# A change to a kernel

A Trainium2 kernel in raw Bass. Each change is traced through the code before it is run; then its result is given, and at the end why.

## The inputs

From the reference program:

~~~python
kernel_name = 'mk_adaln_attn_ffn_d1_seqx_r4_7770c5'
~~~

The reference program's inputs, by name, type and shape:

~~~text
x: float32 [2, 1024, 256]
fside_Bx2_0: float32 [2, 2]
condB_angle: float32 [2]
condB_zX: float32 [2]
condB_zY: float32 [2]
condB_zR: float32 [2]
L0_attn_WQ: float32 [256, 256]
L0_attn_bQ: float32 [256]
L0_attn_WK: float32 [256, 256]
L0_attn_bK: float32 [256]
L0_attn_WV: float32 [256, 256]
L0_attn_bV: float32 [256]
L0_attn_WO: float32 [16, 256]
L0_attn_bO: float32 [256]
L0_ffn_W_router: float32 [256, 8]
L0_ffn_b_router: float32 [8]
L0_ffn_W1: float32 [8, 256, 1024]
L0_ffn_b1: float32 [8, 1024]
L0_ffn_W2: float32 [8, 1024, 256]
L0_ffn_b2: float32 [8, 256]
~~~

## The kernel

This version passes the check below. Parts that the changes do not touch are left out, as marked.

~~~python
from contextlib import ExitStack
import concourse.bass as bass
import numpy as np
from concourse import mybir
ALU = mybir.AluOpType
ACT = mybir.ActivationFunctionType
AX_X = mybir.AxisListType.X
F32 = mybir.dt.float32
BF16 = mybir.dt.bfloat16
I32 = mybir.dt.int32
P = 128
NB, S, D = 2, 1024, 256
H, DH = 16, 16
E, FF = 8, 1024
SB = S // P
NBLK = NB * SB
DC = D // P
# ... lines 18 to 28 left out
PADW = 400
# ... lines 30 to 32 left out
KX = (D - 1) / S
KY = (S - 1) / D
SLOT_TILES = 2 * NB * S // P + E - 1
REGION = NB * S
HG = 4
NG = H // HG
# ... lines 39 to 47 stand in the diff
PART_SLOTS = 4
PROJ_BATCH = QK_CHUNKS + SB // 2
PROJECTION_WORDS = NB * S // P * H * (DH + 1) + 2 * 512 + PART_SLOTS * 3 * 256
ARENA = 37632
NEG = -1.0e30
CONST_PARTS = [("sheared", JB), ("row", SB), ("identity", P), ("mask_qk", P), ("mask_kq", P), ("before", P),
               ("lap_mid", P), ("lap_first", P), ("lap_last", P), ("lap_prev", P), ("lap_next", P),
               ("experts", E), ("tiles", SLOT_TILES), ("column", D), ("ones", P)]
CONST_AT, CONST_W = {}, 0
# ... lines 57 to 59 left out
def constants():
# ... lines 61 to 63 left out
    first, last = second.copy(), second.copy()
    first[1, 0] = 2
# ... lines 66 to 68 left out
    part = {
# ... lines 70 to 82 left out
class Steps:
    def __init__(self, eng, sem, base=0, hold=None):
        self.eng, self.sem, self.base, self.n = eng, sem, base, 0
        self.hold = hold or eng.wait_ge
    def mark(self, ins):
        ins.then_inc(self.sem, 1)
        self.n += 1
    def wait(self):
        self.hold(self.sem, self.base + self.n)
    def do(self, ins):
        self.mark(ins)
        self.wait()
def build(nc, x, shift, angle, zx, zy, zr, wq, bq, wk, bk, wv, bv, wo, bo, wr, br, w1, b1, w2, b2, consts, out):
    ctx = ExitStack()
    with ctx:
        def sb(name, shape, dt=F32):
            return ctx.enter_context(nc.sbuf_tensor(name, shape, dt))
        def sem(name):
            return ctx.enter_context(nc.semaphore(name))
        def dram(name, shape, dt=F32):
            return nc.dram_tensor(name, shape, dt, kind="Internal").ap()
# ... lines 104 to 113 left out
        def const(name):
            at, width = CONST_AT[name]
            return cst[:, at:at + width]
        ident = const("identity")
# ... lines 118 to 134 left out
        x1 = sb("x1", [P, NBLK, D])
# ... lines 136 to 139 left out
        ident_b = sb("ident_b", [P, P], BF16)
        mask_qk = sb("mask_qk", [P, P], BF16)
        mask_kq = sb("mask_kq", [P, P], BF16)
# ... lines 143 to 163 left out
        arena = sb("arena", [P, ARENA])
        def region(first=0):
            at = [first]
            def tile(shape, dt=F32):
                n = int(np.prod(shape))
                words = n if dt != BF16 else (n + 1) // 2
                flat = arena[:, at[0]:at[0] + words]
                at[0] += words
                assert at[0] <= ARENA, at[0]
                if dt != F32:
                    flat = flat.bitcast(dt)
                names = [f"a{i}" for i in range(len(shape))]
                if len(shape) == 1:
                    return flat
                return flat.rearrange(f"p ({' '.join(names)}) -> p {' '.join(names)}",
                                      **{n_: k for n_, k in zip(names, shape)})
            return tile
# ... lines 181 to 194 left out
        tile = region(ARENA - PROJECTION_WORDS)
        v_all = tile([NB, SB, H, DH + 1])
        resid = [tile([512]) for u in range(2)]
# ... lines 198 to 214 stand in the diff
        w1_all = tile([E, DC, FF])
        x_tile = tile([D])
        x_t = tile([DC, P])
# ... lines 218 to 225 left out
        psum = ctx.enter_context(nc.psum_tensor("psum", [P, 8, 512], F32))
        banks = [psum[:, i] for i in range(8)]
# ... lines 228 to 258 left out
        stack_in = sem("stack_in")
        v_ready = sem("v_ready")
        v_group_ready = sem("v_group_ready")
        scored = sem("scored")
        exp_done = sem("exp_done")
        pv_done = sem("pv_done")
        max_scored = sem("max_scored")
        max_read = sem("max_read")
        max_steps = sem("max_steps")
        neg_ready = sem("neg_ready")
        neg_parted = sem("neg_parted")
        neg_in = sem("neg_in")
        o_read = sem("o_read")
        z_turned = sem("z_turned")
        o_normed = sem("o_normed")
        x1_ready = sem("x1_ready")
        norm_steps = sem("norm_steps")
# ... lines 276 to 305 left out
        def warp_stages(eng):
# ... lines 307 to 315 left out
            with eng.Fori(0, SB // 4) as it:
                for i in range(2):
                    n = JB + 1 + i
                    yield "strip", 1, it * 2 + (i + 1), it * 2 + n, n % 2, it + n // 2
                    yield "taps", 0, it * 2 + i
            yield "project", 0
            with eng.Fori(SB // 2, SB) as it:
                yield "taps", 1, it
                yield "maxima", 0, it - SB // 2
# ... lines 325 to 382 stand in the diff
                for j in range(QK_CHUNKS):
                    kind, c, half = j // (2 * DC), j // 2 % DC, j % 2
                    sp.wait_ge(parts_ready, b * QK_CHUNKS + j + 1)
                    u = j % PART_SLOTS
                    sp.dma_start(qk_parts[kind, :, b * D + c * P:b * D + (c + 1) * P, half * 512:(half + 1) * 512]
# ... lines 388 to 390 left out
            def load_stack(n, g):
                if not isinstance(n, int) or n:
                    sp.wait_ge(stack_in, n * STACK_IN)
                for i, pair in enumerate(PRODUCTS):
                    for kind in range(2):
                        sp.dma_start(
                            stacks[i * DH:(i + 1) * DH, bass.ds(g, 1), kind].squeeze(1),
                            qk_parts[kind, pair[kind], bass.ds(n * (HG * DH), HG * DH)]
                            .rearrange("(h d) s -> d h s", h=HG)).then_inc(stack_in, 16)
# ... lines 400 to 403 left out
            for b in range(NB):
                sp.dma_start(padded_v[b, PAD_Y:PAD_Y + S, PAD_X:PAD_X + D], x[b]).then_inc(padded_done, 16)
# ... lines 406 to 417 left out
            for stage, b, *at in warp_stages(sp):
                if stage == "strip":
                    q, n, u, turn = at
# ... lines 421 to 439 left out
            def clear_pairs(part):
                rows = E * REGION // NG
# ... lines 442 to 444 left out
            def load_w1(e):
                sp.dma_start(w1_all[:, bass.ds(e, 1)].squeeze(1),
                             w1[bass.ds(e, 1)].squeeze(0).rearrange("(c p) f -> p c f", p=P)).then_inc(experts_in, 16)
            def load_w2(e):
                sp.dma_start(w2_all[:, e], w2[e].rearrange("(c p) d -> p c d", p=P)).then_inc(experts_in, 16)
# ... lines 450 to 474 stand in the diff
            for e in range(E - 4):
                load_w2(e)
            sp.wait_ge(slots_ready, NB)
# ... lines 478 to 480 left out
            def load_tile(t):
                sp.wait_ge(x_turned, t + 1)
                row = sp.value_load(tile_row[0:1, bass.ds(t, 1)], min_val=0, max_val=E * REGION - P)
                sp.dma_start(x_tile, pairs_x[bass.ds(row, P), :]).then_inc(x_in, 16)
            def load_home(t):
# ... lines 486 to 488 left out
                sp.dma_start(home_col[:], pair_home[bass.ds(row, P), :]).then_inc(home_in, 16)
# ... lines 490 to 512 left out
        def pool_hold(semaphore, value):
            nc.gpsimd.wait_ge(semaphore, value)
            nc.gpsimd.sem_inc(pool_held, 1)
# ... lines 516 to 567 left out
        def _(pool):
# ... lines 569 to 572 left out
            for stage, b, *at in warp_stages(pool):
                if stage == "strip":
                    q, n, u, turn = at
# ... lines 576 to 581 left out
                elif stage == "taps":
                    pair, = at
# ... lines 584 to 607 left out
                    with pool.If(beyond > 0):
                        for u in range(2):
                            steep_block(pool, b, pair * 2 + u, u, it)
            pool.wait_ge(xwT_done, NBLK + 2)
            g_ = nc.gpsimd
            g_.memset(v_group, 0.0).then_inc(v_cleared, 1)
            pool.wait_ge(v_cleared, 2)
            g_.memset(stacks[KROWS:KROWS + 3, :, 1], 1.0).then_inc(v_cleared, 1)
# ... lines 616 to 625 stand in the diff
                    for k in range(2):
                        g_.indirect_dma_start(pairs_x, bass.IndirectOffsetOnAxis(ap=x_index[:, k, i:i + 1], axis=0),
                                              du[:, i], None).then_inc(scattered, 16)
                for i in range(b * SB, (b + 1) * SB):
                    for k in range(2):
                        g_.indirect_dma_start(pair_home, bass.IndirectOffsetOnAxis(ap=x_index[:, k, i:i + 1], axis=0),
# ... lines 632 to 636 left out
            pool.wait_ge(pairs_cleared, 16 * (NG + 1))
# ... lines 638 to 645 left out
        def _(act):
# ... lines 647 to 657 left out
            act.dma_start(wo_rows[0:DH], wo).then_inc(weights_in, 16)
            act.dma_start(wo_rows[DH:DH + 1], bo.unsqueeze(0)).then_inc(weights_in, 16)
            act.dma_start(x1[:].rearrange("p (b i) d -> p b i d", b=NB),
                          x.rearrange("b (i p) d -> p b i d", p=P)).then_inc(weights_in, 16)
            for stage, b, *at in warp_stages(act):
                if stage == "strip":
                    q, n, u, turn = at
                    act.wait_ge(strip_stored[u], turn * 48 + 48)
                    for g in range(3):
                        k, half = g // 2, g % 2
# ... lines 668 to 672 left out
                elif stage == "taps":
                    pair, = at
                    steps = Steps(act, act_hats, pair * 4)
                    for u in range(2):
                        blk = pair * 2 + u
                        act.wait_ge(taps_landed[u], pair * 160 + 160)
# ... lines 679 to 688 left out
                        for ax in range(2):
                            h = hats[u][:, ax]
                            ins = nc.scalar.activation(h[:, 1], h[:, 3], ACT.Relu, bias=const("ones")[:, 0:1],
                                                       scale=-1.0)
                        ins.then_inc(hats_ready, 1)
                    for u in range(2):
                        blk = pair * 2 + u
                        act.wait_ge(warp_turned, blk + 1)
                        nc.scalar.activation(xwT[:, :, bass.ds(blk * P, P)],
                                             banks[6 + u][:, 0:D].rearrange("p (c q) -> p c q", c=DC),
                                             ACT.Copy).then_inc(xwT_done, 1)
                elif stage == "project":
                    act.wait_ge(weights_in, 16 * N_WEIGHTS)
                    for j in range(QK_CHUNKS):
                        kind, c, n = j // (2 * DC), j // 2 % DC, b * QK_CHUNKS + j
                        act.wait_ge(projected, b * PROJ_BATCH + j + 1)
                        if n >= PART_SLOTS:
# ... lines 706 to 741 stand in the diff
            def hidden(t):
                act.wait_ge(h_turned, t + 1)
                e = act.value_load(tile_expert[0:1, bass.ds(t, 1)], min_val=0, max_val=E - 1)
                for f in range(FC):
                    ins = nc.scalar.activation(hidden_t[:, f], banks[3 + f // 4][:, (f % 4) * P:(f % 4 + 1) * P],
# ... lines 747 to 752 left out
        def _(pe):
            pe.wait_ge(consts_in, 48)
            t_ = nc.tensor
            def chunk(bank, g, h, r):
                qb, kc, keys = chunk_of(r)
                head = bass.ds(h, 1)
                diagonal = qb // 4 == kc
                ins = t_.matmul(bank[:, 0:keys],
                                stacks[0:KROWS, bass.ds(g, 1), 0, head, qb * P:(qb + 1) * P].squeeze(1).squeeze(1),
                                stacks[0:KROWS, bass.ds(g, 1), 1, head, kc * 512:kc * 512 + keys].squeeze(1).squeeze(1),
                                start=True, stop=not diagonal)
                if diagonal:
                    at_ = qb * P - kc * 512
                    ins = t_.matmul(bank[:, at_:at_ + P], ident_b[:], mask_qk[:], start=False, stop=True)
                return ins
            def project_qk(bank, b, j):
                kind, c, half = j // (2 * DC), j // 2 % DC, j % 2
# ... lines 770 to 781 left out
            for stage, b, *at in warp_stages(pe):
                if stage == "strip":
                    q, n, u, turn = at
                    pe.wait_ge(band_landed[u], turn * 16 + 16)
                    for g in range(6):
                        k, half = g // 2, g % 2
# ... lines 788 to 792 left out
                        for r in range(4):
                            at_ = (4 * half + r) * PADW + x0
# ... lines 795 to 805 left out
                elif stage == "maxima":
                    h, = at
                    pe.wait_ge(stack_in, STACK_IN)
                    pe.wait_ge(masks_set, 3)
                    for r in range(CHUNKS // HG):
                        pe.wait_ge(max_read, h * (CHUNKS // HG) + (2 if r < 6 else r - 3))
                        chunk(banks[r % 6], 0, h, r).then_inc(max_scored, 1)
                elif stage == "project":
# ... lines 814 to 817 left out
                    if b:
                        pe.wait_ge(max_read, CHUNKS + 2)
                    for j in range(QK_CHUNKS):
                        project_qk(banks[j], b, j).then_inc(projected, 1)
                    for j in range(SB // 2):
                        pe.wait_ge(proj_read, b * QK_CHUNKS + j + 1)
                        project_v(banks[j], b, j).then_inc(projected, 1)
                    pe.wait_ge(proj_read, (b + 1) * QK_CHUNKS)
# ... lines 826 to 855 stand in the diff
                                        start=True, stop=True)
                elif what == "lap":
                    if last:
                        read("attend", min(i + 1, SB // 2 - 1))
# ... lines 860 to 869 left out
                elif what == "turn_du":
                    read("lap", i)
                    for m in range(2 * DC):
                        r, c = m // DC, m % DC
                        rows = du[:, b * SB + 2 * i + r]
# ... lines 875 to 881 left out
                elif what == "rank":
                    pe.wait_ge(chosen_ready, b + 1)
                    own = chosen[:, b * SB * E:(b + 1) * SB * E]
                    t_.matmul(bank[:, 0:SB * E], const("before"), own, start=True, stop=True)
                    ins = t_.matmul(bank[:, SB * E:2 * SB * E], const("ones"), own, start=True, stop=True)
# ... lines 887 to 943 stand in the diff
                    ins = t_.transpose(banks[2][:, c * P:(c + 1) * P], x_tile[:, c * P:(c + 1) * P], ident)
                ins.then_inc(x_turned, 1)
# ... lines 946 to 981 left out
            last = SLOT_TILES - 1
# ... lines 983 to 987 left out
        def _(dve):
# ... lines 989 to 1066 left out
            def rows_of(b):
# ... lines 1068 to 1101 left out
                dve.sem_inc(index_ready, 1)
# ... lines 1103 to 1117 left out
            dve.sem_inc(strips_turned, 12)
            dve.sem_inc(index_ready, 1)
            dve.sem_inc(strip_act, 3)
            dve.sem_inc(strip_dve, 3)
# ... lines 1122 to 1135 stand in the diff
            def what_it_leaves(b, j):
                kind, c, n = j // (2 * DC), j // 2 % DC, b * QK_CHUNKS + j
                dve.wait_ge(first_parts, n + 1)
# ... lines 1139 to 1150 left out
            def largest(bank, h, r):
                qb, kc, keys = chunk_of(r)
                return v.reduce_max(max_parts[:, kc, bass.ds(h * SB + qb, 1)], bank[:, 0:keys], AX_X)
            steps.do(v.memset(max_parts, -3.0e38))
            for stage, b, *at in warp_stages(dve):
                if stage == "strip":
                    q, n, u, turn = at
                    dve.wait_ge(strip_stored[u], turn * 48 + 48)
                    for g in range(3, 6):
                        k, half = g // 2, g % 2
                        w = XBLOCKS[k][1]
                        dve.wait_ge(strips_turned, n * 6 + g + 13)
                        v.tensor_copy(strip[u][0:w, k, 4 * half:4 * half + 4],
                                      banks[g][0:w, :].rearrange("p (r q) -> p r q", r=4)).then_inc(strip_dve, 1)
# ... lines 1165 to 1175 left out
                elif stage == "taps":
                    pair, = at
                    st = Steps(dve, warp_dve, pair * 10)
# ... lines 1179 to 1190 left out
                elif stage == "maxima":
                    h, = at
                    for r in range(CHUNKS // HG):
                        dve.wait_ge(max_scored, h * (CHUNKS // HG) + r + 1)
                        largest(banks[r % 6], h, r).then_inc(max_read, 1)
                elif stage == "project":
# ... lines 1197 to 1216 left out
                    dve.sem_inc(v_ready, 1)
            dve.wait_ge(xwT_done, NBLK + 2)
            steps.do(v.memset(z, 0.0))
            dve.wait_ge(max_read, CHUNKS + 2)
            lg, hot_1, hot_2, cand, both, pos = (rt[:, i] for i in range(6))
# ... lines 1222 to 1240 stand in the diff
                    v.tensor_copy(nr, bank[0:HG * SB, 0:P]).then_inc(max_read, 1)
                    dve.wait_ge(max_read, use + 3)
                    if not isinstance(n, int) or n:
                        dve.wait_ge(neg_in, n * 48)
                    st.do(v.tensor_copy(parts_[:, 0], nr))
                    st.do(v.tensor_tensor(nr, nr, parts_[:, 0], ALU.subtract))
# ... lines 1247 to 1272 stand in the diff
                        dve.sem_inc(x1_ready, SB)
                elif what == "lap":
                    rows = du[:, b * SB + 2 * i:b * SB + 2 * i + 2]
                    v.scalar_tensor_tensor(out=rows, in0=bank.rearrange("p (i d) -> p i d", i=2),
                                           scalar=z_cols[:, 1, b:b + 1], in1=rows, op0=ALU.mult,
                                           op1=ALU.add).then_inc(max_read, 1)
                elif what == "turn_du":
                    v.tensor_copy(du_t[i % 2].rearrange("p r c q -> p (r c q)"), bank).then_inc(max_read, 1)
                elif what == "logits":
                    v.tensor_tensor(lg[:, b * SB + 2 * i:b * SB + 2 * i + 2],
                                    bank[:, 0:2 * E].rearrange("p (i e) -> p i e", e=E),
                                    br_row[:].unsqueeze(1).broadcast_to([P, 2, E]), ALU.add).then_inc(max_read, 1)
                    if i == SB // 2 - 1:
                        dve.wait_ge(max_read, use + 3)
                        choose(b)
                elif what == "rank":
                    place(b, bank)
                    dve.sem_inc(max_read, 1)
                    dve.sem_inc(slots_ready, 1)
                elif what == "turn_b1":
                    v.tensor_copy(b1_cols.rearrange("p e f -> p (e f)"), bank[:, 0:E * FC]).then_inc(max_read, 1)
# ... lines 1294 to 1302 left out
            def choose(b):
# ... lines 1304 to 1319 left out
                dve.sem_inc(chosen_ready, 1)
            def place(b, bank):
# ... lines 1322 to 1324 left out
                before, cand_, idx_ = cand[:, own], cand[:, own], route[:, 6, own]
# ... lines 1326 to 1329 left out
                steps.do(v.tensor_tensor(pos[:, own], rank, before, ALU.add))
                stt(both[:, own], const("experts").unsqueeze(1).broadcast_to([P, SB, E]), float(REGION), pos[:, own],
                    ALU.mult, ALU.add)
                for k, hot in enumerate((hot_1, hot_2)):
                    tt(cand_, hot[:, own], both[:, own], ALU.mult)
# ... lines 1335 to 1349 stand in the diff
            ts(ex[:, 0], ex[:, 0], float(P - 1), ALU.add, 1.0 / P, ALU.mult)
            floor(ex[:, 1], ex[:, 0], ex_i[:], ex[:, 2])
            steps.do(v.tensor_copy(ex[:, 3], ex[:, 1]))
            for e in range(1, E):
                tt(ex[:, 3, e:e + 1], ex[:, 3, e - 1:e], ex[:, 3, e:e + 1], ALU.add)
            dve.wait_ge(pairs_cleared, 16 * (NG + 1))
# ... lines 1356 to 1367 left out
            dve.sem_inc(tiles_ready, 1)
# ... lines 1369 to 1373 left out
            def x_out(t):
                dve.wait_ge(x_turned, t + 2)
                v.tensor_copy(x_t, banks[2][:, 0:D].rearrange("p (c q) -> p c q", c=DC)).then_inc(x_t_ready, 1)
            def h_out(t):
                dve.wait_ge(h_made, t + 1)
                v.tensor_copy(h_tile.rearrange("p (a q) -> p a q", a=2), psum[:, 0:2]).then_inc(h_ready, 1)
# ... lines 1380 to 1408 left out
def kernel(**inputs):
# ... lines 1410 to 1413 left out
    for name in _INS:
        a = np.ascontiguousarray(inputs[name])
        arrays[name] = a
        args.append(nc.dram_tensor(name, a.shape, mybir.dt.from_np(a.dtype), kind="ExternalInput").ap())
    arrays["constants"] = constants()
    args.append(nc.dram_tensor("constants", arrays["constants"].shape, F32, kind="ExternalInput").ap())
    args.append(nc.dram_tensor("result", (NB, S, D), F32, kind="ExternalOutput").ap())
# ... lines 1421 to 1423 left out
~~~

## The check

Each version is built for the chip and then run in the instruction-level simulator with its race detector on. The run must end, and the outputs must be finite and agree with the reference within bounds. A version can fail by a data race, a semaphore race, a deadlock, NaN or inf, wrong values, a read of memory that it has not written, or a refusal by the build. The simulator fills memory that was never written with NaN and refuses most reads of bytes that still belong to an earlier tile. The race detector takes semaphore waits and drains, with what follows from them, as order. Queue order serves between TensorE's matmuls and transposes, except in the row-tile case below; on another engine it does not order a compute instruction's write after an earlier compute instruction's read, whatever the distance. It also counts as data races, when nothing orders them, two engines on one PSUM bank and 32-partition quadrant, reads included; two matmuls from different row tiles of one tiling mode into one bank and quadrant; and two Pool instructions in which different Q7 cores both read or both write the same 16 partitions, the cores being counted from each operand's start partition. A wait on an engine's compute instruction covers its earlier compute instructions. Most reads of SBUF or PSUM bytes last written under another tensor's name are refused, padding included.

## Change 1, to the kernel above

~~~diff
--- before.py
+++ after.py
@@ -39,9 +39,18 @@
 PRODUCTS = [(0, 0), (0, 1), (0, 2), (1, 0), (1, 1), (2, 0)]
 KROWS = DH * len(PRODUCTS)
 CHUNKS = HG * 12
-KEY_BLOCKS = [0, 4, 5, 6, 7, 1, 2, 3]
-CHUNKS_BEFORE = ([2] * 8 + [2, 2, 2, 1] * SB)[:26] + [0] * (SB * HG - 26)
-TURN_UNIT = 26
+STEPS = [(1, 0), (1, 7), (1, 1), (1, 6), (1, 2), (1, 5), (1, 3), (1, 4), (0, 0), (0, 3), (0, 1), (0, 2)]
+NS = len(STEPS)
+LATE_AT = 28180
+HALF_ENDS = {7: 1, 11: 0}
+SCORE_BANKS = 3
+OUT_BANK = 3
+SIDE_BANK = 4
+EARLY_PAIRS = {8: [(0, 7), (1, 7)], 9: [(0, 0), (1, 0)], 10: [(0, 1), (1, 1)], 11: [(0, 5), (1, 5)]}
+LATE_PAIRS = {0: [(0, 4), (1, 4)], 1: [(0, 2), (1, 2)], 2: [(0, 6), (1, 6)], 3: [(0, 9), (1, 9)],
+              4: [(0, 8), (1, 8)], 5: [(0, 3), (1, 3)], 6: [(0, 10), (1, 10)], 7: [(0, 11), (1, 11)]}
+LAST_PAIR = (1, 11)
+TURN_STEP = 8
 STACK_IN = 16 * 2 * len(PRODUCTS)
 N_WEIGHTS = 3 + 2 + 1 + 2 + 1 + 6
 QK_CHUNKS = 2 * DC * S // 512
@@ -198,17 +207,17 @@
         parts = [tile([3, 512], BF16) for u in range(PART_SLOTS)]
         tile = region()
         stacks = tile([NG, 2, HG, S], BF16)
-        probs = [[tile([S]) for h in range(HG)] for u in range(2)]
-        v_group = tile([SB, HG, 32])
+        probs = [[tile([512]) for h in range(HG)] for u in range(2)]
+        v_group = tile([2, SB, HG, 32])
         neg_max = tile([HG * SB])
         neg_rows = tile([P])
         neg_parts = tile([3, P], BF16)
-        o_group = tile([S])
+        o_group = tile([2, 512])
         normed = tile([4 * HG, DH + 1])
         inverse = tile([4 * HG])
         head_sum = tile([4, DH + 1])
         z = tile([NB, SB, DH + 1])
-        z_t = tile([S])
+        z_t = region(LATE_AT)([S])
         max_parts = region(ARENA - PROJECTION_WORDS - 2 * HG * SB)([2, HG * SB])
         du_t = [z_t[:, u * 512:(u + 1) * 512].rearrange("p (r c q) -> p r c q", r=2, c=DC) for u in range(2)]
         tile = region()
@@ -325,58 +334,58 @@
             yield "project", 1
         ROUTE_PLAN = [("lap", 0), ("lap", 1), ("lap", 2), ("lap", 3), ("turn_du", 0), ("turn_du", 1), ("logits", 0),
                       ("turn_du", 2), ("logits", 1), ("turn_du", 3), ("logits", 2), ("logits", 3), ("rank", 0)]
-        def side_plan(last, chunks, project):
-            plan = [[] for _ in range(SB * HG)]
-            i = 0
-            for unit in range(SB * HG):
-                for _ in range(CHUNKS_BEFORE[unit] if chunks else 0):
-                    plan[unit].append(("chunk", i))
-                    i += 1
-            if last:
-                plan[2 * HG - 1] += [("sum", 0), ("sum", 1)]
-            if project:
-                plan[3 * HG - 1] += [("turn_z", 0), ("turn_z", 1)]
-                plan[4 * HG - 1] += [("attend", k) for k in range(4)]
-            if chunks:
-                plan[TURN_UNIT] += [("turn_max", 0)]
+        def attention_plan():
+            plan = [[[] for _ in STEPS] for _ in range(2 * NG)]
+            for n in range(2 * NG):
+                at = plan[n]
+                for s in range(NS):
+                    if n == 0 and s in LATE_PAIRS:
+                        early = [pair for t in sorted(EARLY_PAIRS) for pair in EARLY_PAIRS[t]]
+                        at[s] += [("pair", early[s], 1)] + [("pair", p, 1) for p in LATE_PAIRS[s]]
+                    elif n + 1 < 2 * NG and s in LATE_PAIRS:
+                        at[s] += [("pair", p, n + 1) for p in LATE_PAIRS[s]]
+                    elif n + 2 < 2 * NG and s in EARLY_PAIRS:
+                        at[s] += [("pair", p, n + 2) for p in EARLY_PAIRS[s]]
+                if n + 1 < 2 * NG:
+                    at[TURN_STEP].append(("turn_max", 0, n + 1))
+                at[10].insert(0, ("sum", 1, n))
+                if n:
+                    at[2].insert(0, ("sum", 0, n - 1))
+                if n == NG:
+                    for i, s in ((0, 3), (1, 4)):
+                        at[s].append(("turn_z", i, 0))
+                    for i, s in ((0, 5), (1, 6), (2, 7), (3, 8)):
+                        at[s].append(("attend", i, 0))
+                if n == 2 * NG - 1:
+                    for (what, i), s in zip(ROUTE_PLAN, (1, 2, 3, 4, 5, 6, 6, 7, 7, 8, 8, 9, 11)):
+                        at[s].append((what, i, 0))
             return plan
-        def uses_of(plan):
-            return sum(map(len, plan))
+        ATTENTION = attention_plan()
+        FIRST_USE = CHUNKS + 1
+        LAST_USES = FIRST_USE + sum(len(uses) for at in ATTENTION for uses in at)
+        LAST_PLAN = ([("sum", 0, 2 * NG - 1), ("turn_z", 0, 1), ("turn_z", 1, 1)] + [("attend", k, 1) for k in range(4)]
+                     + [("turn_b1", 0, 1)] + [(what, i, 1) for what, i in ROUTE_PLAN])
+        LAST_RING = [4, 6, 5, 7, 0, 1, 2, 3]
+        USE_OF = {}
+        for n_, at_ in enumerate(ATTENTION):
+            for uses_ in at_:
+                for what_ in uses_:
+                    USE_OF[what_] = FIRST_USE + len(USE_OF)
+        for what_ in LAST_PLAN:
+            USE_OF[what_] = FIRST_USE + len(USE_OF)
+        assert USE_OF["sum", 0, 2 * NG - 1] == LAST_USES
+        USE_OF["turn_max", 0, 0] = CHUNKS
+        def side_banks(use):
+            if use >= LAST_USES:
+                return LAST_RING[(use - LAST_USES) % len(LAST_RING)]
+            return SIDE_BANK + 2 * (use % 2)
+        def uses_read_before(use):
+            if use >= LAST_USES:
+                return LAST_USES + max(use - LAST_USES - len(LAST_RING) + 1, 0)
+            return use - 1
         def chunk_of(r):
             qb, kc = (r, 0) if r < 4 else (4 + (r - 4) // 2, (r - 4) % 2)
             return qb, kc, min((qb + 1) * P - kc * 512, 512)
-        PLAN = side_plan(True, True, False)
-        FIRST_PLAN = side_plan(False, True, False)
-        NEXT_PLAN = side_plan(True, True, True)
-        END_PLAN = side_plan(True, False, False)
-        for step, use in enumerate(ROUTE_PLAN):
-            END_PLAN[min(9 + step, SB * HG - 1) if step < len(ROUTE_PLAN) - 1 else SB * HG - 1].append(use)
-        def attention_groups(eng):
-            m = CHUNKS + 1
-            yield 0, 0, 1, m, FIRST_PLAN, True
-            m += uses_of(FIRST_PLAN)
-            with eng.Fori(1, NG - 1) as g:
-                yield g, g, g + 1, (g - 1) * uses_of(PLAN) + m, PLAN, False
-            m += uses_of(PLAN) * (NG - 2)
-            yield NG - 1, NG - 1, 0, m, PLAN, False
-            m += uses_of(PLAN)
-            yield NG, 0, 1, m, NEXT_PLAN, False
-            m += uses_of(NEXT_PLAN)
-            with eng.Fori(1, NG - 1) as g:
-                yield g + NG, g, g + 1, (g - 1) * uses_of(PLAN) + m, PLAN, False
-            m += uses_of(PLAN) * (NG - 2)
-            yield 2 * NG - 1, NG - 1, None, m, END_PLAN, False
-        LAST_PLAN = ([("sum", 0), ("sum", 1), ("turn_z", 0), ("turn_z", 1)] + [("attend", k) for k in range(4)]
-                     + [("turn_b1", 0)] + ROUTE_PLAN)
-        LAST_BANKS = 8
-        def side_bank(last, use):
-            return (banks[(6 + use) % LAST_BANKS], LAST_BANKS) if last else (banks[6 + use % 2], 2)
-        def uses_until(plan, what):
-            return [use for unit in plan for use in unit].index(what) + 1
-        def z_batch(n):
-            return 0 if isinstance(n, int) and n <= NG or not isinstance(n, int) and n.max_val <= NG else 1
-        LAST_USES = (CHUNKS + 1 + uses_of(FIRST_PLAN) + uses_of(PLAN) * 2 * (NG - 2) + uses_of(PLAN)
-                     + uses_of(NEXT_PLAN) + uses_of(END_PLAN))
         @block.sync
         def _(sp):
             def store_parts(b):
@@ -450,25 +459,25 @@
             sp.wait_ge(homes_set, 1)
             sp.dma_start(pair_home.rearrange("(q p) one -> q (p one)", p=P), no_home).then_inc(pairs_cleared, 16)
             store_neg(0, 0)
-            with sp.Fori(0, NG - 1) as g:
+            for g in range(NG - 1):
                 store_neg(g + 1, g + 1)
-                sp.wait_ge(pv_done, (g + 1) * SB + 2)
+                sp.wait_ge(pv_done, (g + 1) * NS)
                 load_stack(g + NG, g)
                 clear_pairs(g)
             store_neg(NG, 0)
-            sp.wait_ge(pv_done, NG * SB + 2)
+            sp.wait_ge(pv_done, NG * NS)
             load_stack(2 * NG - 1, NG - 1)
             clear_pairs(NG - 1)
             load_w2(E - 1)
-            with sp.Fori(1, NG) as g:
+            for g in range(1, NG):
                 store_neg(g + NG, g)
-                sp.wait_ge(pv_done, (g + NG) * SB + 2)
+                sp.wait_ge(pv_done, (g + NG) * NS)
                 for i in range(2):
                     load_w1(g * 2 - 2 + i)
             sp.wait_ge(v_group_ready, 2 * NG)
             for e in (E - 3, E - 2):
                 load_w2(e)
-            sp.wait_ge(pv_done, 2 * NG * SB + 2)
+            sp.wait_ge(pv_done, 2 * NG * NS)
             for e in (E - 2, E - 1):
                 load_w1(e)
             sp.wait_ge(x1_ready, NBLK)
@@ -616,10 +625,12 @@
             pool.wait_ge(v_cleared, 3)
             def groups_of_v(b):
                 pool.wait_ge(v_ready, b + 1)
-                with pool.Fori(0, NG) as g:
-                    pool_hold(pv_done, (g + b * NG) * SB + 2)
-                    g_.tensor_copy(v_group[:, :, :, 0:DH + 1],
-                                   v_all[:, b, :, bass.ds(g * HG, HG)]).then_inc(v_group_ready, 1)
+                for g in range(NG):
+                    n = b * NG + g
+                    if n >= 2:
+                        pool.wait_ge(pv_done, (n - 1) * NS)
+                    g_.tensor_copy(v_group[:, n % 2, :, :, 0:DH + 1],
+                                   v_all[:, b, :, g * HG:(g + 1) * HG]).then_inc(v_group_ready, 1)
             def scatter(b):
                 pool.wait_ge(slots_ready, b + 1)
                 for i in range(b * SB, (b + 1) * SB):
@@ -706,36 +717,39 @@
                             act.wait_ge(parts_stored[j % PART_SLOTS], 16 * (n // PART_SLOTS))
                         nc.scalar.activation(parts[j % PART_SLOTS][:, 0], banks[j], ACT.Identity,
                                              bias=bqk[:, kind, c:c + 1]).then_inc(first_parts, 1)
-            def exponentials(n, j):
-                kt = KEY_BLOCKS[j]
-                act.wait_ge(pv_done, n * SB + (j + 1))
-                for h in range(HG):
-                    act.wait_ge(scored, n * (SB * HG) + (j * HG + h + 1))
-                    slot = (j * HG + h) % 2
-                    nc.scalar.activation(
-                        probs[j % 2][h][:, kt * P:S],
-                        psum[:, 2 * slot:2 * slot + 2].rearrange("p a q -> p (a q)")[:, kt * P:S],
-                        ACT.Exp, scale=DH ** -0.5).then_inc(exp_done, 1)
-            def copy_output(n):
-                act.wait_ge(pv_done, n * SB + (SB + 2))
-                act.wait_ge(o_normed, n + 1)
-                nc.scalar.activation(o_group.rearrange("p (a q) -> p a q", a=2), psum[:, 4:6],
-                                     ACT.Copy).then_inc(o_read, 1)
+            def exponential(n, s, h):
+                half, kt = STEPS[s]
+                at = n * NS + s
+                turn = at * HG + h
+                q0 = max(kt * P - half * 512, 0)
+                if at >= 2:
+                    act.wait_ge(pv_done, at - 1)
+                act.wait_ge(scored, turn + 1)
+                nc.scalar.activation(probs[at % 2][h][:, q0:512], banks[turn % SCORE_BANKS][:, q0:512],
+                                     ACT.Exp, scale=DH ** -0.5).then_inc(exp_done, 1)
+            def copy_output(n, half):
+                drain = 2 * n + 1 - half
+                act.wait_ge(pv_done, n * NS + (NS if half == 0 else 8))
+                if drain >= 2:
+                    act.wait_ge(o_normed, drain - 1)
+                nc.scalar.activation(o_group[:, half], banks[OUT_BANK], ACT.Copy).then_inc(o_read, 1)
             def scale(b):
                 act.wait_ge(x1_ready, SB * (b + 1))
                 nc.scalar.activation(du[:, b * SB:(b + 1) * SB].rearrange("p i d -> p (i d)"),
                                      x1[:, b * SB:(b + 1) * SB].rearrange("p i d -> p (i d)"), ACT.Identity,
                                      bias=z_cols[:, 4, b:b + 1], scale=z_cols[:, 3, b:b + 1]).then_inc(scaled, 1)
             act.wait_ge(z_ready, 2)
-            for n, _, _, _, plan, first in attention_groups(act):
-                if plan is END_PLAN:
+            for n in range(2 * NG):
+                if n == 2 * NG - 1:
                     scale(0)
-                exponentials(n, 0)
-                if not first:
-                    copy_output(n - 1)
-                for j in range(1, SB):
-                    exponentials(n, j)
-            copy_output(2 * NG - 1)
+                for s in range(NS):
+                    for h in range(HG):
+                        exponential(n, s, h)
+                        if h == 2 and s == 8:
+                            copy_output(n, 1)
+                        if h == 2 and s == 0 and n:
+                            copy_output(n - 1, 0)
+            copy_output(2 * NG - 1, 0)
             scale(1)
             act.wait_ge(gap_ready, 1)
             nc.scalar.activation(route[:, 1], route[:, 0], ACT.Exp).then_inc(gap_exp, 1)
@@ -826,30 +840,31 @@
                     pe.wait_ge(v_ready, b + 1)
             pe.wait_ge(masks_set, 3)
             pe.wait_ge(xwT_done, NBLK + 2)
-            def side(n, g, first_use, use, what, i):
-                last = isinstance(n, int) and n == 2 * NG
-                b = 1 if last else 0
-                plan = [LAST_PLAN] if last else END_PLAN
-                bank, again = side_bank(last, use)
-                pe.wait_ge(max_read, first_use + max(use - again + 1, 0) + 2)
+            def side(what, i, m):
+                use = USE_OF[what, i, m]
+                last = use >= LAST_USES
+                b = m
+                bank = banks[side_banks(use)]
+                pe.wait_ge(max_read, uses_read_before(use) + 2)
                 def read(what_, i_):
-                    pe.wait_ge(max_read, first_use + uses_until(plan, (what_, i_)) + 2)
-                if what == "chunk":
-                    ins = chunk(bank, g, i // (CHUNKS // HG), i % (CHUNKS // HG))
+                    pe.wait_ge(max_read, USE_OF[what_, i_, b] + 1 + 2)
+                if what == "pair":
+                    pair, r = i
+                    for k in range(2):
+                        ins = chunk(banks[side_banks(use) + k], m % NG, 2 * pair + k, r)
                 elif what == "turn_max":
-                    pe.wait_ge(neg_ready, n + 1)
+                    pe.wait_ge(neg_ready, m + 1)
                     ins = t_.transpose(bank[0:HG * SB, 0:P], neg_max, ident)
                 elif what == "sum":
-                    pe.wait_ge(o_read, n + 1)
+                    pe.wait_ge(o_read, 2 * m + 1 - i + 1)
                     for k in range(4):
-                        at_ = (4 * i + k) * P
-                        ins = t_.transpose(bank[:, k * P:(k + 1) * P], o_group[:, at_:at_ + P], ident)
+                        ins = t_.transpose(bank[:, k * P:(k + 1) * P], o_group[:, i, k * P:(k + 1) * P], ident)
                 elif what == "turn_z":
-                    pe.wait_ge(o_normed, n + 1)
+                    pe.wait_ge(o_normed, 2 * NG * (b + 1))
                     for k in range(4):
-                        ins = t_.transpose(bank[0:DH + 1, k * P:(k + 1) * P], z[:, z_batch(n), 4 * i + k], ident)
+                        ins = t_.transpose(bank[0:DH + 1, k * P:(k + 1) * P], z[:, b, 4 * i + k], ident)
                 elif what == "attend":
-                    pe.wait_ge(z_turned, z_batch(n) + 1)
+                    pe.wait_ge(z_turned, b + 1)
                     for k in range(2):
                         at_ = (2 * i + k) * P
                         ins = t_.matmul(bank[:, k * D:(k + 1) * D], z_t[0:DH + 1, at_:at_ + P], wo_rows[:],
@@ -887,57 +902,61 @@
                 elif what == "turn_b1":
                     ins = t_.transpose(bank[:, 0:E * FC], b1_rows[:], const("identity")[0:E * FC, 0:E * FC])
                 ins.then_inc(max_scored, 1)
-            def weighted(n, j, half):
-                kt = KEY_BLOCKS[j]
-                if half:
-                    pe.wait_ge(exp_done, n * (SB * HG) + (HG * (j + 1) + 2))
-                    if j == 0:
-                        pe.wait_ge(o_read, n + 1)
-                        pe.wait_ge(v_group_ready, n + 1)
+            def weighted(n, s):
+                half, kt = STEPS[s]
+                at = n * NS + s
+                q0 = max(kt * P - half * 512, 0)
+                first, last = kt == 0, s in HALF_ENDS
+                pe.wait_ge(exp_done, (at + 1) * HG)
+                if first:
+                    pe.wait_ge(v_group_ready, n + 1)
+                    if 2 * n + 1 - half:
+                        pe.wait_ge(o_read, 2 * n + 1 - half)
+                for h in range(HG):
+                    ins = t_.matmul(banks[OUT_BANK][32 * h:32 * h + 32, q0:512], v_group[:, n % 2, kt, h],
+                                    probs[at % 2][h][:, q0:512], start=first, stop=last)
+                ins.then_inc(pv_done, 1)
+            def score(n, s, h):
+                half, kt = STEPS[s]
+                g = n % NG
+                turn = (n * NS + s) * HG + h
+                if turn >= SCORE_BANKS:
+                    pe.wait_ge(exp_done, turn - SCORE_BANKS + 1)
                 q0 = max(kt * P, half * 512)
-                for h in range(HG):
-                    ins = t_.matmul(banks[4 + half][32 * h:32 * h + 32, q0 - half * 512:512],
-                                    v_group[:, kt, h], probs[j % 2][h][:, q0:(half + 1) * 512],
-                                    start=j == 0, stop=j == SB - 1)
-                if half == 0 or kt >= SB // 2:
-                    ins.then_inc(pv_done, 1)
-            def score(n, g, j, h):
-                kt = KEY_BLOCKS[j]
-                unit = j * HG + h
-                pe.wait_ge(exp_done, n * (SB * HG) + (unit + 1))
-                for half in range(kt // 4, 2):
-                    q0 = max(kt * P, half * 512)
-                    bank = banks[2 * (unit % 2) + half]
-                    diagonal = q0 == kt * P
-                    ins = t_.matmul(bank[:, q0 - half * 512:512],
-                                    stacks[0:KROWS + 3, bass.ds(g, 1), 1, h, kt * P:(kt + 1) * P].squeeze(1),
-                                    stacks[0:KROWS + 3, bass.ds(g, 1), 0, h, q0:(half + 1) * 512].squeeze(1),
-                                    start=True, stop=not diagonal)
-                    if diagonal:
-                        at_ = kt * P - half * 512
-                        ins = t_.matmul(bank[:, at_:at_ + P], ident_b[:], mask_kq[:], start=False, stop=True)
+                bank = banks[turn % SCORE_BANKS]
+                diagonal = q0 == kt * P
+                ins = t_.matmul(bank[:, q0 - half * 512:512],
+                                stacks[0:KROWS + 3, g, 1, h, kt * P:(kt + 1) * P],
+                                stacks[0:KROWS + 3, g, 0, h, q0:(half + 1) * 512], start=True, stop=not diagonal)
+                if diagonal:
+                    at_ = kt * P - half * 512
+                    ins = t_.matmul(bank[:, at_:at_ + P], ident_b[:], mask_kq[:], start=False, stop=True)
                 ins.then_inc(scored, 1)
-            side(0, 0, CHUNKS, 0, "turn_max", 0)
+            side("turn_max", 0, 0)
             pe.wait_ge(v_cleared, 3)
-            for n, g, following, uses, plan, first in attention_groups(pe):
+            before = None
+            for n in range(2 * NG):
                 pe.wait_ge(neg_in, n * 48 + 48)
-                if following is not None:
-                    pe.wait_ge(stack_in, n * STACK_IN + 2 * STACK_IN)
-                use = 0
-                for j in range(SB):
-                    for h in range(HG):
-                        for what, i in plan[j * HG + h]:
-                            side(n + 1 if what == "turn_max" else n, following, uses, use, what, i)
-                            use += 1
-                        score(n, g, j, h)
-                        if h % 2 and (j or not first):
-                            half = 1 - h // 2
-                            if half or KEY_BLOCKS[j - 1] < SB // 2:
-                                weighted(n if j else n - 1, (j - 1) % SB, half)
-            for half in (1, 0):
-                weighted(2 * NG - 1, SB - 1, half)
-            for use, (what, i) in enumerate(LAST_PLAN):
-                side(2 * NG, None, LAST_USES, use, what, i)
+                for s in range(NS):
+                    uses = ATTENTION[n][s]
+                    if s == 0 and n + 1 < 2 * NG:
+                        pe.wait_ge(stack_in, (min(n + 2, 2 * NG - 1) + 1) * STACK_IN)
+                    score(n, s, 0)
+                    for use in uses[:1]:
+                        side(*use)
+                    score(n, s, 1)
+                    score(n, s, 2)
+                    if before is not None:
+                        weighted(*before)
+                    before = n, s
+                    for use in uses[1:2]:
+                        side(*use)
+                    score(n, s, 3)
+                    for use in uses[2:]:
+                        side(*use)
+            weighted(*before)
+            for use in LAST_PLAN:
+                side(*use)
             def turn_x(t):
                 pe.wait_ge(x_in, t * 16 + 16)
                 for c in range(DC):
@@ -1122,14 +1141,10 @@
             dve.sem_inc(strip_stored[0], 48)
             dve.sem_inc(strip_stored[1], 48)
             dve.sem_inc(warp_mixed, 2)
-            dve.sem_inc(exp_done, 2)
-            dve.sem_inc(pv_done, 2)
             dve.sem_inc(max_read, 2)
-            dve.sem_inc(o_read, 1)
             dve.sem_inc(x_turned, 1)
             dve.sem_inc(h_ready, 1)
             dve.sem_inc(y_ready, 1)
-            dve.sem_inc(o_normed, 1)
             for o, name in ((ident_b, "identity"), (mask_qk, "mask_qk"), (mask_kq, "mask_kq")):
                 v.tensor_copy(o[:], const(name)).then_inc(masks_set, 1)
             dve.sem_inc(xwT_done, 2)
@@ -1222,19 +1237,23 @@
             def negate(n):
                 Steps(dve, max_steps, n * 4).do(v.tensor_tensor(neg_max, max_parts[:, 0], max_parts[:, 1], ALU.max))
                 v.tensor_scalar(neg_max, neg_max, -1.0, None, ALU.mult).then_inc(neg_ready, 1)
-            def side(n, first_use, k, what, i):
-                use = first_use + k
-                last = isinstance(n, int) and n == 2 * NG
-                b = 1 if last else 0
-                bank, _ = side_bank(last, k)
+            def side(what, i, m):
+                use = USE_OF[what, i, m]
+                n = b = m
+                at = side_banks(use)
+                bank = banks[at]
                 if what == "lap" and i == 0:
                     react(b)
                 dve.wait_ge(max_scored, use + 1)
-                if what == "chunk":
-                    largest(bank, i // (CHUNKS // HG), i % (CHUNKS // HG)).then_inc(max_read, 1)
-                    if i == CHUNKS - 1:
+                if what == "pair":
+                    pair, r = i
+                    qb, kc, keys = chunk_of(r)
+                    part = max_parts[:, kc].rearrange("p (h q) -> p h q", h=HG)
+                    v.reduce_max(part[:, 2 * pair:2 * pair + 2, qb], psum[:, at:at + 2, 0:keys],
+                                 AX_X).then_inc(max_read, 1)
+                    if i == LAST_PAIR:
                         dve.wait_ge(max_read, use + 3)
-                        negate(n + 1)
+                        negate(m)
                 elif what == "turn_max":
                     st = Steps(dve, max_steps, n * 4 + 1)
                     nr, parts_ = neg_rows[0:HG * SB], neg_parts[0:HG * SB]
@@ -1247,26 +1266,25 @@
                     st.do(v.tensor_copy(parts_[:, 1], nr))
                     v.tensor_tensor(parts_[:, 2], nr, parts_[:, 1], ALU.subtract).then_inc(neg_parted, 1)
                 elif what == "sum":
-                    st = Steps(dve, norm_steps, (n - 1) * 5 + 3 * i)
+                    turn = 2 * n + 1 - i
+                    st = Steps(dve, norm_steps, turn * 2)
+                    if turn:
+                        dve.wait_ge(o_normed, turn)
                     o = bank.rearrange("p (k c) -> p k c", c=32)
                     st.do(v.reciprocal(inverse, o[:, :, DH]))
                     v.tensor_tensor(normed, o[:, :, 0:DH + 1], inverse.unsqueeze(2).broadcast_to([P, 4 * HG, DH + 1]),
                                     ALU.mult).then_inc(max_read, 1)
                     dve.wait_ge(max_read, use + 3)
                     st.do(v.tensor_reduce(head_sum, normed.rearrange("p (k h) d -> p k d h", h=HG), AX_X, ALU.add))
-                    zb = z[:, z_batch(n), 4 * i:4 * i + 4]
-                    ins = v.tensor_tensor(zb, zb, head_sum, ALU.add)
-                    if i:
-                        ins.then_inc(o_normed, 1)
-                    else:
-                        st.do(ins)
+                    zb = z[:, n // NG, 4 * i:4 * i + 4]
+                    v.tensor_tensor(zb, zb, head_sum, ALU.add).then_inc(o_normed, 1)
                 elif what == "turn_z":
                     v.tensor_copy(z_t[0:DH + 1, i * 512:(i + 1) * 512], bank[0:DH + 1, :]).then_inc(max_read, 1)
                     if i:
                         dve.wait_ge(max_read, use + 3)
                         dve.sem_inc(z_turned, 1)
                 elif what == "attend":
-                    rows = x1[:, z_batch(n) * SB + 2 * i:z_batch(n) * SB + 2 * i + 2]
+                    rows = x1[:, b * SB + 2 * i:b * SB + 2 * i + 2]
                     v.tensor_tensor(rows, rows, bank.rearrange("p (i d) -> p i d", i=2), ALU.add).then_inc(max_read, 1)
                     if i == 3:
                         dve.wait_ge(max_read, use + 3)
@@ -1335,15 +1353,13 @@
                     steps.do(v.tensor_reduce(idx_, cand_, AX_X, ALU.add))
                     steps.do(v.tensor_copy(x_index[:, k, own], idx_))
             negate(0)
-            side(0, CHUNKS, 0, "turn_max", 0)
-            for n, g, following, uses, plan, first in attention_groups(dve):
-                use = 0
-                for unit in plan:
-                    for what, i in unit:
-                        side(n + 1 if what == "turn_max" else n, uses, use, what, i)
-                        use += 1
-            for use, (what, i) in enumerate(LAST_PLAN):
-                side(2 * NG, LAST_USES, use, what, i)
+            side("turn_max", 0, 0)
+            for at_ in ATTENTION:
+                for uses in at_:
+                    for use in uses:
+                        side(*use)
+            for use in LAST_PLAN:
+                side(*use)
             gap, e_gap, m1, m2, w_1, w_2, _, den = (route[:, i] for i in range(8))
             tt(gap, m2, m1, ALU.subtract)
             dve.sem_inc(gap_ready, 1)
~~~

### Trace

1. Hunks, in the diff's order.
 - Constants: `STEPS` has 12 (half, key block) steps. Scores use banks 0-2, output bank 3, side work banks 4-7. `LATE_AT = 28180`.
 - Arena: `probs` become 512 wide, `v_group` has two slots, `o_group` two halves. `z_t` moves to `region(LATE_AT)([S])`; `max_parts` keeps its place.
 - Plan: `ATTENTION`, `USE_OF`, `side_banks` and `uses_read_before` replace the group loops.
 - SP: unrolled loops; `pv_done` counts 12 per group.
 - Pool: `v_group` copies alternate slots and wait on `pv_done`.
 - ACT: `exponential` per half; `copy_output` per half.
 - PE: `side`, `weighted`, `score` and the main loop are rewritten.
 - DVE: presets of `exp_done`, `pv_done`, `o_read` and `o_normed` are dropped; `side` and its loop are rewritten.

2. Score banks. `pe.wait_ge(exp_done, turn - SCORE_BANKS + 1)`: turn 3 waits for 1, so exponential 0 has read bank 0. The last turn, 383, waits for 381, which covers turn 380 in bank 2. Turns 0-2 have no wait, but `side("turn_max", 0, 0)` first waits `max_read >= 47 + 2`, so chunks 0-46 are read; chunk 47 sat in bank 5 (r = 11). Banks 0-2 are free of maxima, and use 48 takes bank 4.

3. Side banks. Use 49 takes banks 6 and 7 and waits for 50, all 48 chunks being read. Use 50 takes 4 and 5 and waits for 51, which covers use 48 with two presets counted. A pair's two banks are read by one `reduce_max` of `psum[:, at:at + 2, 0:keys]`, one PSUM input. At `LAST_USES` the ring starts at bank 4 and waits for every earlier use; the final `sum` also waits `o_read` 16. Banks do not collide here.

4. Does the output bank get reused early? `weighted(n, 0)` waits `o_read >= 2n`, `weighted(n, 8)` waits 2n+1. `copy_output(n, 1)` waits `pv_done >= 12n + 8` and is drain 2n, raising `o_read` to 2n+1. For n = 0: step 8 waits for 1, and ACT copies after exponential (8, 2), whose score PE issues before `weighted(0, 7)`. For n = 7 the end copy waits 96 and raises 16. The cycle ACT to PE to ACT therefore advances. Drain 2n waits `o_normed >= 2n - 1`, the sum two drains back.

5. Accumulation: key block 0 is first in each half with `q0 = 0`, so all 512 columns are started; heads lie in different 32-partition quadrants, and the Trainium skill's PSUM page clears written bits per bank and quadrant. Later blocks add on the right columns.

6. `probs[at % 2]` waits `pv_done >= at - 1`, so step at-2 has been consumed. Pool's slot n % 2 waits `(n - 1) * 12`, so group n-2 has ended. Stack loads: n = 2 needs five loads, the fifth gated by `pv_done` 12; n = 5 needs eight, gated by 48. No cycle appears. `norm_steps` advances two per sum, starting at `turn * 2`; `max_steps` advances four per group. Both agree.

7. The arena must be added up, in words. Stacks 16384; probs 8 x 512 = 4096, to 20480; `v_group` 2048, to 22528; `neg_max` 32, `neg_rows` 128, `neg_parts` 192, to 22880; `o_group` 1024, to 23904; `normed` 272, `inverse` 16, `head_sum` 68, `z` 272, to 24532. Below `LATE_AT` there is no clash from these.
 `z_t` runs 28180 to 29204. `PROJECTION_WORDS` = 16 x 16 x 17 + 1024 + 4 x 768 = 4352 + 1024 + 3072 = 8448, so `v_all` starts at 37632 - 8448 = 29184. `max_parts` starts 64 words lower: 29120 to 29184.
 All of `max_parts` lies inside `z_t`, at columns 940 to 1003, and 20 words of `v_all` lie under the remainder. In the old layout `z_t` ended at 24532 + 4096 - 1024 + 1024 = 28628, below 29120.

8. Are the two alive at one time? In group n = 4, `("turn_z", 0, 0)` sits at step 3 and `("turn_z", 1, 0)` at step 4, the latter writing `z_t[0:17, 512:1024]`. The late pairs for group 5 fill steps 0-7 of n = 4, its early pairs having run at n = 3 steps 8-11. `negate(5)` comes after (1, 11) at step 7. So the maxima are live across the write. The 20 words of `v_all` belong to batch 0, already copied by group 3; that part is harmless.

9. First consequence: on partitions 0-16, the maxima for group 5 gathered through step 4 become z values before `negate(5)`. A wrong shift cancels in the softmax unless it is far off, so this alone need not change the answer.

10. Second consequence, in the other direction. After `turn_z` 1, DVE still executes pairs before `attend` 3 at step 8: r = 3 (step 5, qb 3, kc 0), r = 10 (qb 7, kc 0), r = 11 (qb 7, kc 1), and r = 7 for group 6 at step 8 (qb 5, kc 1), which the plan lists ahead of `attend` 3. Each writes four head columns at `kc * 32 + h * 8 + qb`, sixteen columns in all. For r = 3, h = 0 that is word 29123, which is `z_t` column 943.
 `attend` 3 reads `z_t[0:DH + 1, 768:896]` and `896:1024` as stationary data. Those sixteen tokens get raw score maxima in place of attention sums, for all 17 contraction rows, and the result is added to `x1` of batch 0. No later line rewrites it; `x1_ready` follows, and router and experts use it.

11. Is it instead caught as a race? Let pair (1, 7) at step 8 be use k, `turn_max` k+1, `attend` 3 k+2. Attend waits `max_read >= k + 1 + 2`, covering use k, so the pair's write is ordered before the read. The next pair (0, 0) on DVE waits `max_scored` for its own use, raised by a PE matmul after attend; the stated rule makes that cover attend. The `turn_z` and pair writes are on one engine, and `negate` waits `max_read` before it reads. Both views are named `arena`, so the other-name refusal does not catch it. The values stay finite unless group 5's wrong shift overflows.

12. `w2_all` is defined in lines left out; nothing is assumed of it.

13. Weighing: synchronisation and banks close on the printed counts. The overlap of `z_t` with `max_parts` is certain on every schedule and is ordered, so it should reach the comparison as finite, wrong batch-0 rows. An overflow to inf from the spoiled shift, or an unseen race over the same bytes, ranks below. The forecast is wrong values.

Verdict before the run: it gives wrong values (chance of passing: 6 in 100).

### Result

The version failed with a data race.

~~~text
RaceCondition: Single-core race (core 0)
WRITE(arena) without proper synchronization with prior op WRITE(arena) which is DVE instruction #608, but this WRITE is only synchronized with DVE instructions through #607.
Prior Instruction I-9382 : DVE TensorReduce wait:S[max_scored]>=176 out=[dt.float32@arena_set+29142:[[37632, 128], [8, 2]]] in=[dt.float32@psum_set+3072:[[4096, 128], [512, 2], [1, 512]]] op=AluOpType.max axis=AxisListType.X  update:S[max_read]++1
Current Instruction I-9384 : DVE TensorCopy wait:S[max_scored]>=177 out=[dt.float32@arena_set+28692:[[37632, 17], [1, 512]]] in=[dt.float32@psum_set+2048:[[4096, 17], [1, 512]]]  update:S[max_read]++1
~~~

## Trying a fix

Step 7 found this overlap. I-9382 (DVE #608) writes `max_parts` word 29142, pair `(1, 8)`; I-9384, `turn_z` 1, writes 28692 to 29203. No wait covers #608. `z_t` needs separate words: 27604 to 28628, its old ones, avoid `max_parts` and likely every unprinted tenant.

~~~diff
--- before.py
+++ after.py
@@ -42,5 +42,5 @@
 STEPS = [(1, 0), (1, 7), (1, 1), (1, 6), (1, 2), (1, 5), (1, 3), (1, 4), (0, 0), (0, 3), (0, 1), (0, 2)]
 NS = len(STEPS)
-LATE_AT = 28180
+LATE_AT = 27604
 HALF_ENDS = {7: 1, 11: 0}
 SCORE_BANKS = 3
~~~

`z_t` now ends at 28628, which is 492 words below `max_parts` at 29120, and starts above `z`, which ends at 24532. `du_t` moves with it. The spoiled maxima and attention rows disappear too. No count changes. The remaining risk is a second fault after group 4, in the batch 0 routing uses or the `LAST_PLAN` ring. The printed waits show none, so a pass is likelier. Chance of passing: 84 in 100.

The patched version passed the check.

The run confirms that moving `z_t` off `max_parts` removes the race and that nothing behind it fails the check; the patched version was not run on a chip. The patch cures the fault: the two views share no word, with no wait added and nothing of the change given up. That the old words avoid "likely every unprinted tenant" was a guess at left-out lines, which the pass does not confirm.

## Why change 1 failed

The rule that decides the case comes from the message: two overlapping writes on DVE need synchronization beyond queue order. The ring wait of the later use, `uses_read_before(use) + 2`, reaches only the use before the pair, so nothing orders the pair's write with `turn_z` 1.

Before the change no order was needed, because `z_t` ended at 28628, below `max_parts`. On a chip the printed code shows harm too (not run): even with those writes in order, later pairs overwrite `z_t` columns before `attend` 3 reads them.

The trace in hindsight. Steps 7 and 8 found the overlap, and step 8 even named the write that collides. Step 11 went wrong: "The `turn_z` and pair writes are on one engine". It took queue order on DVE as order between overlapping writes, although the check takes semaphore waits and drains as order and names queue order as serving only between TensorE instructions. The Trainium skill's VectorE page says the drain is not a data-visibility fence and does not make a same-engine read after write safe; that is a neighbouring case, and write after write is settled here by the message.

The printed `return use - 1` would have shown it: use 176 waits for 177, while the end of use 175 makes `max_read` 178. Step 11 tested a later pair against `attend` but never the pair directly before `turn_z`. Step 13 therefore said that the overlap "is ordered" and that synchronisation closes, both of which are false for this pair of writes, and ranked the race below wrong values.

The wrong values of step 10 follow from the code but were not seen in a run; the patched version lacks them, since `z_t` and `max_parts` no longer share words.

To carry over. When a buffer in a shared arena is moved onto one that is still live, compare each overlapping write with the operation directly before it on the same VectorE queue: a ring wait that covers only the use before that one leaves the two writes unordered for the race detector.
